# A change to a kernel

A Trainium2 kernel in raw Bass. Each change is traced through the code before it is run; then its result is given, and at the end why.

## The inputs

From the reference program:

~~~python
kernel_name = 'mk_dlrm_tower_d1_rec_r8_dc2d2c'
~~~

The reference program's inputs, by name, type and shape:

~~~text
r_dense: float32 [512, 128]
ids: int32 [512, 26]
tbl_0: float32 [1250, 128]
tbl_1: float32 [125000, 128]
tbl_2: float32 [1250, 128]
tbl_3: float32 [1250, 128]
tbl_4: float32 [1000, 128]
tbl_5: float32 [1250, 128]
tbl_6: float32 [1250, 128]
tbl_7: float32 [1000, 128]
tbl_8: float32 [1000, 128]
tbl_9: float32 [1250, 128]
tbl_10: float32 [1250, 128]
tbl_11: float32 [1000, 128]
tbl_12: float32 [1000, 128]
tbl_13: float32 [12500, 128]
tbl_14: float32 [1250, 128]
tbl_15: float32 [1000, 128]
tbl_16: float32 [1250, 128]
tbl_17: float32 [1250, 128]
tbl_18: float32 [1250, 128]
tbl_19: float32 [12500, 128]
tbl_20: float32 [1000, 128]
tbl_21: float32 [1000, 128]
tbl_22: float32 [1000, 128]
tbl_23: float32 [12500, 128]
tbl_24: float32 [1250, 128]
tbl_25: float32 [1000, 128]
W_top1: float32 [479, 512]
b_top1: float32 [512]
W_top2: float32 [512, 256]
b_top2: float32 [256]
W_top3: float32 [256, 1]
~~~

## The kernel

This version passes the check below.

~~~python
from contextlib import ExitStack
import concourse.bass as bass
from concourse import mybir
VOCABS = [1250, 125000, 1250, 1250, 1000, 1250, 1250, 1000, 1000, 1250, 1250, 1000, 1000, 12500, 1250, 1000,
          1250, 1250, 1250, 12500, 1000, 1000, 1000, 12500, 1250, 1000]
P = 128
B = 512
F = len(VOCABS)
HOT = [4, 7, 8, 11]
GATHERED = [f for f in range(F) if f not in HOT]
NH, NG = len(HOT), len(GATHERED)
V = F + 1
KH = 8
HP = VOCABS[HOT[0]] // KH
HALF = 64
TILE = 2 * HALF
TILES = B // TILE
HALVES = B // HALF
SLOT_HALVES = 4
CHUNKS = HALF * NG // P
PIECES = 4
PS = HALF // PIECES
GROUP = 4
GROUPS = PS // GROUP
QUAD = 32
SLOTS = (F + 3) // 4
H1, H2 = 512, 256
N1, N2 = H1 // P, H2 // P
BANK = 512
def program(nc, table, ids, row_base, dense_t, hot_table, hot_ids, hot_rows, w1_pairs, w1_dense, b1, w2, b2, w3, y):
    f32, f32r, i32, u32 = mybir.dt.float32, mybir.dt.float32r, mybir.dt.int32, mybir.dt.uint32
    ALU = mybir.AluOpType
    ACT = mybir.ActivationFunctionType
    with ExitStack() as ctx:
        def sb(name, shape, dt=f32):
            return ctx.enter_context(nc.sbuf_tensor(name, shape, dt))
        def ps(name, shape):
            return ctx.enter_context(nc.psum_tensor(name, shape, f32))
        def sem(name):
            return ctx.enter_context(nc.semaphore(name))
        ids_sb = sb("ids_sb", [P, HALVES, CHUNKS], i32)
        base_sb = sb("base_sb", [P, CHUNKS], i32)
        rows = sb("rows", [P, SLOT_HALVES, CHUNKS], i32)
        next_rows = sb("next_rows", [P, SLOT_HALVES, CHUNKS], i32)
        gathered = sb("gathered", [P, SLOT_HALVES, CHUNKS, P])
        ident = sb("ident", [P, P])
        hot_sb = sb("hot_sb", [HP, NH, KH, P])
        hot_high = sb("hot_high", [HP, NH, KH, P], f32r)
        hot_low = sb("hot_low", [HP, NH, KH, P], f32r)
        hot_ids_sb = sb("hot_ids_sb", [HP, NH, B], i32)
        hot_rows_sb = sb("hot_rows_sb", [HP, KH])
        onehot = sb("onehot", [HP, 2, KH, B], f32r)
        extra = sb("extra", [P, NH + 1, B])
        vecs = sb("vecs", [P, 2, HALF, QUAD])
        pairs = sb("pairs", [P, SLOTS, TILE])
        w1p_sb = sb("w1p_sb", [P, SLOTS, H1])
        w1d_sb = sb("w1d_sb", [P, H1])
        b1_sb = sb("b1_sb", [P, N1])
        w2_sb = sb("w2_sb", [P, N1, H2])
        b2_sb = sb("b2_sb", [P, N2])
        w3_sb = sb("w3_sb", [P, N2])
        h1_sb = sb("h1_sb", [P, N1, TILE])
        h2_sb = sb("h2_sb", [P, N2, TILE])
        y_sb = sb("y_sb", [1, B])
        turned = ps("turned", [P, PIECES, BANK])
        dots = ps("dots", [P, 2, GROUPS, P])
        spare = ps("spare", [P, 2, BANK])
        h1_ps = [spare[:, 0, 0:TILE], spare[:, 0, TILE:2 * TILE], spare[:, 1, 0:TILE], turned[:, 3, 0:TILE]]
        h2_ps = turned[:, 0:N2, 0:TILE]
        y_ps = turned[0:1, N2, 0:TILE]
        ids_in = sem("ids_in")
        base_in = sem("base_in")
        dense_in = sem("dense_in")
        hot_in = [sem(f"hot_in{f}") for f in range(NH)]
        hot_ids_in = [sem(f"hot_ids_in{f}") for f in range(NH)]
        hot_rows_in = sem("hot_rows_in")
        w1_in = sem("w1_in")
        w2_in = sem("w2_in")
        ident_zero = sem("ident_zero")
        ident_ready = sem("ident_ready")
        half_begun = sem("half_begun")
        rows_ready = sem("rows_ready")
        next_ready = sem("next_ready")
        landed = [sem(f"landed{c}") for c in range(SLOT_HALVES * CHUNKS)]
        ids_ready = sem("ids_ready")
        high_ready = sem("high_ready")
        low_ready = sem("low_ready")
        onehot_ready = sem("onehot_ready")
        found_ready = sem("found_ready")
        found_out = sem("found_out")
        turned_ready = sem("turned_ready")
        vecs_dve = sem("vecs_dve")
        vecs_act = sem("vecs_act")
        extra_cols = sem("extra_cols")
        dots_ready = sem("dots_ready")
        pad_zero = sem("pad_zero")
        pairs_dve = sem("pairs_dve")
        pairs_act = sem("pairs_act")
        h1_low = sem("h1_low")
        h1_mid = sem("h1_mid")
        pairs_free = sem("pairs_free")
        h1_dve = sem("h1_dve")
        h1_act = sem("h1_act")
        h2_sum = sem("h2_sum")
        h2_dve = sem("h2_dve")
        h2_act = sem("h2_act")
        y_sum = sem("y_sum")
        y_ready = sem("y_ready")
        stored = sem("stored")
        def piece_parts(k):
            lo, hi = k * PS * NG, (k + 1) * PS * NG
            whole, some = [], []
            for c in range(lo // P, -(-hi // P)):
                a, b = max(lo - c * P, 0), min(hi - c * P, P)
                if (a, b) == (0, P):
                    whole.append((c, a, b, c * P - lo))
                    continue
                if a == QUAD and b > 2 * QUAD:
                    some.append((c, a, 2 * QUAD, c * P + a - lo))
                    a = 2 * QUAD
                some.append((c, a, b, c * P + a - lo))
            return whole, some
        def evacuate(copy, half, k):
            src = turned[:, k, 0:PS * NG].rearrange("p (s f) -> p s f", f=NG)
            return copy(vecs[:, half, k * PS:(k + 1) * PS, 0:NG], src)
        def spread(copy, half, k, quads):
            for j in quads:
                for q in range(4):
                    n = (F - q + 3) // 4
                    s0 = half * HALF + k * PS + j
                    cols = dots[QUAD * j:QUAD * j + F, k % 2, :, V * j + 1 + q:V * j + 1 + q + 4 * (n - 1) + 1:4]
                    dst = pairs[QUAD * q:QUAD * q + F, 0:n, s0:s0 + PS - GROUP + 1:GROUP]
                    last = copy(dst, cols.rearrange("p g t -> p t g"))
            return last
        block = ctx.enter_context(nc.Block())
        @block.sync
        def _(sp):
            sp.dma_start(ids_sb[:, :, :], ids).then_inc(ids_in, 16)
            for f in range(NH):
                sp.dma_start(hot_sb[:, f, :, :], hot_table[:, f, :, :]).then_inc(hot_in[f], 16)
            sp.dma_start(extra[:, NH, :], dense_t).then_inc(dense_in, 16)
            sp.dma_start(w1p_sb[:, :, :], w1_pairs).then_inc(w1_in, 16)
            sp.dma_start(w1d_sb[:, :], w1_dense).then_inc(w1_in, 16)
            sp.dma_start(w2_sb[:, :, :], w2).then_inc(w2_in, 16)
            sp.wait_ge(next_ready, 1)
            for h in range(SLOT_HALVES):
                sp.wait_ge(turned_ready, PIECES * (h + 1))
                sp.wait_ge(rows_ready, 16 * (h + 1))
                sp.dma_start(rows[:, h, :], next_rows[:, h, :]).then_inc(rows_ready, 16)
            sp.wait_ge(y_ready, TILES)
            sp.dma_start(y, y_sb[:, :]).then_inc(stored, 16)
            sp.wait_ge(stored, 16)
        @block.gpsimd
        def _(pool):
            nc.gpsimd.memset(ident[:, :], 0.0).then_inc(ident_zero, 1)
            pool.wait_ge(ident_zero, 1)
            nc.gpsimd.affine_select(out=ident[:, :], in_=ident[:, :], compare_op=ALU.not_equal, fill=1.0,
                                    base=0, pattern=[[-1, P]], channel_multiplier=1).then_inc(ident_ready, 1)
            nc.gpsimd.memset(vecs[:, :, :, V:QUAD], 0.0).then_inc(pad_zero, 1)
            nc.gpsimd.memset(pairs[:, :, :], 0.0).then_inc(pairs_free, 1)
            with pool.Fori(0, TILES // 2) as u:
                for h in range(SLOT_HALVES):
                    pool.wait_ge(rows_ready, 16 * (h + 1) * u + 16)
                    pool.sem_inc(half_begun, 1)
                    for c in range(CHUNKS):
                        nc.gpsimd.indirect_dma_start(
                            gathered[:, h, c, :], None, table,
                            bass.IndirectOffsetOnAxis(rows[:, h, c:c + 1].bitcast(u32), 0),
                        ).then_inc(landed[h * CHUNKS + c], 16)
        @block.tensor
        def _(pe):
            def transposes(u, v, half, k):
                def one(c, a, b, col):
                    return nc.tensor.transpose(turned[:, k, col:col + b - a], gathered[a:b, 2 * v + half, c, :],
                                               ident[a:b, a:b])
                whole, some = piece_parts(k)
                for part in some[:1] + some[-1:] + whole:
                    pe.wait_ge(landed[(2 * v + half) * CHUNKS + part[0]], 16 * u + 16)
                    if part in whole:
                        one(*part)
                for part in some:
                    last = one(*part)
                last.then_inc(turned_ready, 1)
            def dot_products(t, half, k):
                n = 8 * t + 4 * half + k
                pe.wait_ge((vecs_dve, vecs_act)[k % 2], 4 * t + 2 * half + k // 2 + 1)
                if 4 * half + k >= 2:
                    pe.wait_ge(pairs_dve, n - 1)
                    pe.wait_ge(pairs_act, n - 1)
                for g in range(GROUPS):
                    at = k * PS + g * GROUP
                    group = vecs[:, half, at:at + GROUP, :]
                    last = nc.tensor.matmul(dots[:, k % 2, g, 0:GROUP * V], group.rearrange("p s v -> p (s v)"),
                                            group[:, :, 0:V], start=True, stop=True)
                last.then_inc(dots_ready, 1)
            def one_hot_lookups():
                for f in range(NH):
                    pe.wait_ge(high_ready, f + 1)
                    pe.wait_ge(low_ready, f + 1)
                    if f >= 2:
                        pe.wait_ge(found_out, f - 1)
                    for k in range(KH):
                        pe.wait_ge(onehot_ready, KH * f + k + 1)
                        for part in (hot_high, hot_low):
                            last = nc.tensor.matmul(spare[:, f % 2, :], part[:, f, k, :], onehot[:, f % 2, k, :],
                                                    start=k == 0 and part is hot_high,
                                                    stop=k == KH - 1 and part is hot_low)
                    last.then_inc(found_ready, 1)
            def mlp(t):
                dense = vecs[:, :, :, F].rearrange("p h s -> p (h s)")
                def dense_share(i):
                    nc.tensor.matmul(h1_ps[i], w1d_sb[:, i * P:(i + 1) * P], dense, start=True, stop=False)
                for i in (0, 2, 3):
                    dense_share(i)
                pe.wait_ge(pairs_dve, 8 * t + 8)
                pe.wait_ge(pairs_act, 8 * t + 8)
                for i in range(N1):
                    if i == 1:
                        dense_share(i)
                    for s in range(SLOTS):
                        last = nc.tensor.matmul(h1_ps[i], w1p_sb[:, s, i * P:(i + 1) * P], pairs[:, s, :],
                                                start=False, stop=s == SLOTS - 1)
                    if i:
                        last.then_inc((h1_low, h1_mid, pairs_free)[i - 1], 1)
                for i in range(N1):
                    if i == 0:
                        pe.wait_ge(h1_dve, 2 * t + 1)
                    if i == 2:
                        pe.wait_ge(h1_dve, 2 * t + 2)
                    if i == 3:
                        pe.wait_ge(h1_act, t + 1)
                    for o in range(N2):
                        last = nc.tensor.matmul(h2_ps[:, o, :], w2_sb[:, i, o * P:(o + 1) * P],
                                                h1_sb[:, i, :], start=i == 0, stop=i == N1 - 1)
                        if i == N1 - 1:
                            last.then_inc(h2_sum, 1)
                pe.wait_ge(h2_dve, t + 1)
                pe.wait_ge(h2_act, t + 1)
                for o in range(N2):
                    last = nc.tensor.matmul(y_ps, w3_sb[:, o:o + 1], h2_sb[:, o, :],
                                            start=o == 0, stop=o == N2 - 1)
                last.then_inc(y_sum, 1)
                pe.wait_ge(y_ready, t + 1)
            def half_tile(t, u, v, half):
                transposes(u, v, half, 0)
                for k in range(1, PIECES):
                    late = half == 1 and k == PIECES - 1
                    if not late:
                        transposes(u, v, half, k)
                    if k == 1 and half == 0:
                        pe.wait_ge(extra_cols, t + 1)
                    dot_products(t, half, k - 1)
                    if late:
                        transposes(u, v, half, k)
                dot_products(t, half, PIECES - 1)
            one_hot_lookups()
            pe.wait_ge(ident_ready, 1)
            pe.wait_ge(pad_zero, 1)
            pe.wait_ge(found_out, NH)
            pe.wait_ge(w1_in, 32)
            pe.wait_ge(w2_in, 64)
            with pe.Fori(0, TILES // 2) as u:
                for v in range(2):
                    t = 2 * u + v
                    half_tile(t, u, v, 0)
                    half_tile(t, u, v, 1)
                    mlp(t)
        @block.vector
        def _(dve):
            copy = nc.vector.tensor_copy
            def half_tile(t, half):
                def vectors(k):
                    dve.wait_ge(turned_ready, 8 * t + 4 * half + k + 1)
                    evacuate(copy, half, k).then_inc(vecs_dve, 1)
                def products(k):
                    dve.wait_ge(dots_ready, 8 * t + 4 * half + k + 1)
                    spread(copy, half, k, (0, 1)).then_inc(pairs_dve, 1)
                vectors(0)
                if half == 0:
                    dve.wait_ge(pairs_free, t + 1)
                products(0)
                vectors(2)
                products(1)
                products(2)
                products(PIECES - 1)
            def mlp(t):
                def relu(i):
                    return nc.vector.tensor_scalar(h1_sb[:, i, :], h1_ps[i], b1_sb[:, i:i + 1], 0.0,
                                                   ALU.add, ALU.max)
                dve.wait_ge(h1_low, t + 1)
                relu(0)
                relu(1).then_inc(h1_dve, 1)
                dve.wait_ge(h1_mid, t + 1)
                relu(2).then_inc(h1_dve, 1)
                dve.wait_ge(h2_sum, N2 * t + 1)
                nc.vector.tensor_scalar(h2_sb[:, 0, :], h2_ps[:, 0, :], b2_sb[:, 0:1], 0.0,
                                        ALU.add, ALU.max).then_inc(h2_dve, 1)
                dve.wait_ge(y_sum, t + 1)
                copy(y_sb[0:1, bass.ds(t * TILE, TILE)], y_ps).then_inc(y_ready, 1)
            dve.wait_ge(ids_in, 16)
            dve.wait_ge(base_in, 16)
            base_all = base_sb[:, :].unsqueeze(1).to_broadcast([P, SLOT_HALVES, CHUNKS])
            nc.vector.tensor_tensor(rows[:, :, :], ids_sb[:, 0:SLOT_HALVES, :], base_all,
                                    ALU.add).then_inc(rows_ready, 16)
            nc.vector.tensor_tensor(next_rows[:, :, :], ids_sb[:, SLOT_HALVES:HALVES, :], base_all,
                                    ALU.add).then_inc(next_ready, 1)
            dve.wait_ge(hot_rows_in, 16)
            for f in range(NH):
                dve.wait_ge(high_ready, f + 1)
                nc.vector.tensor_tensor(hot_low[:, f, :, :], hot_sb[:, f, :, :], hot_high[:, f, :, :].bitcast(f32),
                                        ALU.subtract).then_inc(low_ready, 1)
                dve.wait_ge(ids_ready, f + 1)
                if f >= 2:
                    dve.wait_ge(found_ready, f - 1)
                for k in range(KH):
                    nc.vector.tensor_scalar(onehot[:, f % 2, k, :], turned[0:HP, f, :], hot_rows_sb[:, k:k + 1],
                                            None, ALU.is_equal).then_inc(onehot_ready, 1)
            dve.wait_ge(w2_in, 64)
            with dve.Fori(0, TILES // 2) as u:
                for v in range(2):
                    half_tile(2 * u + v, 0)
                    half_tile(2 * u + v, 1)
                    mlp(2 * u + v)
        @block.scalar
        def _(act):
            def copy(dst, src):
                return nc.scalar.activation(dst, src, ACT.Copy)
            act.dma_start(base_sb[:, :], row_base).then_inc(base_in, 16)
            for f in range(NH):
                act.dma_start(hot_ids_sb[:, f, :], hot_ids[f:f + 1, :].to_broadcast([HP, B])
                              ).then_inc(hot_ids_in[f], 16)
                if f == 0:
                    act.dma_start(hot_rows_sb[:, :], hot_rows).then_inc(hot_rows_in, 16)
            act.dma_start(b1_sb[:, :], b1).then_inc(w2_in, 16)
            act.dma_start(b2_sb[:, :], b2).then_inc(w2_in, 16)
            act.dma_start(w3_sb[:, :], w3).then_inc(w2_in, 16)
            def half_tile(t, half):
                def vectors(k):
                    act.wait_ge(turned_ready, 8 * t + 4 * half + k + 1)
                    evacuate(copy, half, k).then_inc(vecs_act, 1)
                def products(k):
                    act.wait_ge(dots_ready, 8 * t + 4 * half + k + 1)
                    spread(copy, half, k, (2, 3)).then_inc(pairs_act, 1)
                if half == 0:
                    act.wait_ge(pairs_free, t + 1)
                    copy(vecs[:, :, :, NG:V].rearrange("p h s v -> p v (h s)"),
                         extra[:, :, bass.ds(t * TILE, TILE)]).then_inc(extra_cols, 1)
                vectors(1)
                products(0)
                products(1)
                vectors(3)
                products(2)
                products(PIECES - 1)
            def mlp(t):
                act.wait_ge(pairs_free, t + 2)
                nc.scalar.activation(h1_sb[:, 3, :], h1_ps[3], ACT.Relu, bias=b1_sb[:, 3:4]).then_inc(h1_act, 1)
                act.wait_ge(h2_sum, N2 * t + 2)
                nc.scalar.activation(h2_sb[:, 1, :], h2_ps[:, 1, :], ACT.Relu,
                                     bias=b2_sb[:, 1:2]).then_inc(h2_act, 1)
            for f in range(NH):
                act.wait_ge(hot_in[f], 16)
                copy(hot_high[:, f, :, :], hot_sb[:, f, :, :]).then_inc(high_ready, 1)
                act.wait_ge(hot_ids_in[f], 16)
                copy(turned[0:HP, f, :], hot_ids_sb[:, f, :]).then_inc(ids_ready, 1)
            for f in range(NH):
                act.wait_ge(found_ready, f + 1)
                copy(extra[:, f, :], spare[:, f % 2, :]).then_inc(found_out, 1)
            act.wait_ge(found_out, NH)
            act.wait_ge(dense_in, 16)
            act.wait_ge(w2_in, 64)
            with act.Fori(0, TILES) as t:
                half_tile(t, 0)
                half_tile(t, 1)
                mlp(t)
def kernel(**inputs):
    import numpy as np
    import concourse.bacc as bacc
    from concourse.bass_utils import run_bass_kernel_spmd
    x = {name: np.asarray(a) for name, a in inputs.items()}
    def chunked(a):
        return np.ascontiguousarray(a.reshape(-1, CHUNKS, P).transpose(2, 0, 1))
    first = np.cumsum([0] + [VOCABS[f] for f in GATHERED[:-1]]).astype(np.int32)
    w1 = x["W_top1"]
    ref_number = [f + 1 for f in GATHERED + HOT] + [0]
    pair_row = {pair: r for r, pair in enumerate(zip(*np.triu_indices(V, k=1)))}
    w1_pairs = np.zeros((P, SLOTS, H1), w1.dtype)
    for m in range(1, V):
        for n in range(m):
            r = pair_row[tuple(sorted((ref_number[n], ref_number[m])))]
            w1_pairs[QUAD * ((m - 1) % 4) + n, (m - 1) // 4] = w1[r]
    n_pairs = V * F // 2
    arrays = {
        "table": np.concatenate([x[f"tbl_{f}"] for f in GATHERED]),
        "ids": chunked(x["ids"][:, GATHERED]),
        "row_base": chunked(np.tile(first, (HALF, 1)))[:, 0, :],
        "dense_t": np.ascontiguousarray(x["r_dense"].T),
        "hot_table": np.ascontiguousarray(
            np.stack([x[f"tbl_{f}"].reshape(HP, KH, P) for f in HOT], axis=1)),
        "hot_ids": np.ascontiguousarray(x["ids"][:, HOT].T),
        "hot_rows": np.arange(HP * KH, dtype=np.float32).reshape(HP, KH),
        "w1_pairs": w1_pairs,
        "w1_dense": np.ascontiguousarray(w1[n_pairs:]),
        "b1": np.ascontiguousarray(x["b_top1"].reshape(N1, P).T),
        "w2": np.ascontiguousarray(x["W_top2"].reshape(N1, P, H2).transpose(1, 0, 2)),
        "b2": np.ascontiguousarray(x["b_top2"].reshape(N2, P).T),
        "w3": np.ascontiguousarray(x["W_top3"].reshape(N2, P).T),
    }
    nc = bacc.Bacc("TRN2", target_bir_lowering=False, num_devices=1)
    aps = [nc.dram_tensor(name, a.shape, mybir.dt.from_np(a.dtype), kind="ExternalInput").ap()
           for name, a in arrays.items()]
    y = nc.dram_tensor("y", (1, B), mybir.dt.float32, kind="ExternalOutput").ap()
    program(nc, *aps, y)
    r = run_bass_kernel_spmd(nc, [arrays], core_ids=[0])
    return r.results[0]["y"].reshape(B, 1)
~~~

## The check

Each version is built for the chip and then run in the instruction-level simulator with its race detector on. The run must end, and the outputs must be finite and agree with the reference within bounds. A version can fail by a data race, a semaphore race, a deadlock, NaN or inf, wrong values, a read of memory that it has not written, or a refusal by the build. The simulator fills memory that was never written with NaN and refuses most reads of bytes that still belong to an earlier tile.

## Change 1, to the kernel above

~~~diff
--- before.py
+++ after.py
@@ -16,7 +16,6 @@
 TILE = 2 * HALF
 TILES = B // TILE
 HALVES = B // HALF
-SLOT_HALVES = 4
 CHUNKS = HALF * NG // P
 PIECES = 4
 PS = HALF // PIECES
@@ -40,9 +39,9 @@
             return ctx.enter_context(nc.semaphore(name))
         ids_sb = sb("ids_sb", [P, HALVES, CHUNKS], i32)
         base_sb = sb("base_sb", [P, CHUNKS], i32)
-        rows = sb("rows", [P, SLOT_HALVES, CHUNKS], i32)
-        next_rows = sb("next_rows", [P, SLOT_HALVES, CHUNKS], i32)
-        gathered = sb("gathered", [P, SLOT_HALVES, CHUNKS, P])
+        all_rows = sb("all_rows", [P, HALVES, CHUNKS], i32)
+        rows = sb("rows", [P, 2, CHUNKS], i32)
+        gathered = sb("gathered", [P, 2, CHUNKS, P])
         ident = sb("ident", [P, P])
         hot_sb = sb("hot_sb", [HP, NH, KH, P])
         hot_high = sb("hot_high", [HP, NH, KH, P], f32r)
@@ -65,9 +64,10 @@
         turned = ps("turned", [P, PIECES, BANK])
         dots = ps("dots", [P, 2, GROUPS, P])
         spare = ps("spare", [P, 2, BANK])
-        h1_ps = [spare[:, 0, 0:TILE], spare[:, 0, TILE:2 * TILE], spare[:, 1, 0:TILE], turned[:, 3, 0:TILE]]
-        h2_ps = turned[:, 0:N2, 0:TILE]
-        y_ps = turned[0:1, N2, 0:TILE]
+        h1_ps = [spare[:, i // 2, i % 2 * TILE:(i % 2 + 1) * TILE] for i in range(N1)]
+        h2_ps = [spare[:, o, 2 * TILE:3 * TILE] for o in range(N2)]
+        y_ps = spare[0:1, 0, 3 * TILE:4 * TILE]
+        hot_ids_ps = [dots[0:HP, i, :, :].rearrange("p g c -> p (g c)") for i in range(2)]
         ids_in = sem("ids_in")
         base_in = sem("base_in")
         dense_in = sem("dense_in")
@@ -79,9 +79,9 @@
         ident_zero = sem("ident_zero")
         ident_ready = sem("ident_ready")
         half_begun = sem("half_begun")
+        rows_found = sem("rows_found")
         rows_ready = sem("rows_ready")
-        next_ready = sem("next_ready")
-        landed = [sem(f"landed{c}") for c in range(SLOT_HALVES * CHUNKS)]
+        landed = [sem(f"landed{c}") for c in range(2 * CHUNKS)]
         ids_ready = sem("ids_ready")
         high_ready = sem("high_ready")
         low_ready = sem("low_ready")
@@ -97,7 +97,6 @@
         pairs_dve = sem("pairs_dve")
         pairs_act = sem("pairs_act")
         h1_low = sem("h1_low")
-        h1_mid = sem("h1_mid")
         pairs_free = sem("pairs_free")
         h1_dve = sem("h1_dve")
         h1_act = sem("h1_act")
@@ -105,7 +104,7 @@
         h2_dve = sem("h2_dve")
         h2_act = sem("h2_act")
         y_sum = sem("y_sum")
-        y_ready = sem("y_ready")
+        y_out = sem("y_out")
         stored = sem("stored")
         def piece_parts(k):
             lo, hi = k * PS * NG, (k + 1) * PS * NG
@@ -120,34 +119,43 @@
                     a = 2 * QUAD
                 some.append((c, a, b, c * P + a - lo))
             return whole, some
-        def evacuate(copy, half, k):
+        def evacuate(copy, m):
+            half, k = divmod(m, PIECES)
             src = turned[:, k, 0:PS * NG].rearrange("p (s f) -> p s f", f=NG)
             return copy(vecs[:, half, k * PS:(k + 1) * PS, 0:NG], src)
-        def spread(copy, half, k, quads):
+        def spread(copy, m, quads):
             for j in quads:
                 for q in range(4):
                     n = (F - q + 3) // 4
-                    s0 = half * HALF + k * PS + j
-                    cols = dots[QUAD * j:QUAD * j + F, k % 2, :, V * j + 1 + q:V * j + 1 + q + 4 * (n - 1) + 1:4]
+                    s0 = m * PS + j
+                    cols = dots[QUAD * j:QUAD * j + F, m % 2, :, V * j + 1 + q:V * j + 1 + q + 4 * (n - 1) + 1:4]
                     dst = pairs[QUAD * q:QUAD * q + F, 0:n, s0:s0 + PS - GROUP + 1:GROUP]
                     last = copy(dst, cols.rearrange("p g t -> p t g"))
             return last
         block = ctx.enter_context(nc.Block())
         @block.sync
         def _(sp):
+            def hot_ids_load(f):
+                sp.dma_start(hot_ids_sb[:, f, :], hot_ids[f:f + 1, :].to_broadcast([HP, B])
+                             ).then_inc(hot_ids_in[f], 16)
             sp.dma_start(ids_sb[:, :, :], ids).then_inc(ids_in, 16)
             for f in range(NH):
                 sp.dma_start(hot_sb[:, f, :, :], hot_table[:, f, :, :]).then_inc(hot_in[f], 16)
+                if f + 1 < NH:
+                    hot_ids_load(f + 1)
             sp.dma_start(extra[:, NH, :], dense_t).then_inc(dense_in, 16)
             sp.dma_start(w1p_sb[:, :, :], w1_pairs).then_inc(w1_in, 16)
             sp.dma_start(w1d_sb[:, :], w1_dense).then_inc(w1_in, 16)
             sp.dma_start(w2_sb[:, :, :], w2).then_inc(w2_in, 16)
-            sp.wait_ge(next_ready, 1)
-            for h in range(SLOT_HALVES):
-                sp.wait_ge(turned_ready, PIECES * (h + 1))
-                sp.wait_ge(rows_ready, 16 * (h + 1))
-                sp.dma_start(rows[:, h, :], next_rows[:, h, :]).then_inc(rows_ready, 16)
-            sp.wait_ge(y_ready, TILES)
+            sp.dma_start(b1_sb[:, :], b1).then_inc(w2_in, 16)
+            sp.dma_start(b2_sb[:, :], b2).then_inc(w2_in, 16)
+            sp.dma_start(w3_sb[:, :], w3).then_inc(w2_in, 16)
+            sp.wait_ge(rows_found, 1)
+            for h in range(2, HALVES):
+                sp.wait_ge(turned_ready, 4 * h - 4)
+                sp.wait_ge(rows_ready, 16 * (h - 1))
+                sp.dma_start(rows[:, h % 2, :], all_rows[:, h, :]).then_inc(rows_ready, 16)
+            sp.wait_ge(y_out, TILES + 1)
             sp.dma_start(y, y_sb[:, :]).then_inc(stored, 16)
             sp.wait_ge(stored, 16)
         @block.gpsimd
@@ -158,154 +166,143 @@
                                     base=0, pattern=[[-1, P]], channel_multiplier=1).then_inc(ident_ready, 1)
             nc.gpsimd.memset(vecs[:, :, :, V:QUAD], 0.0).then_inc(pad_zero, 1)
             nc.gpsimd.memset(pairs[:, :, :], 0.0).then_inc(pairs_free, 1)
-            with pool.Fori(0, TILES // 2) as u:
-                for h in range(SLOT_HALVES):
-                    pool.wait_ge(rows_ready, 16 * (h + 1) * u + 16)
+            def gather(half):
+                for c in range(CHUNKS):
+                    nc.gpsimd.indirect_dma_start(
+                        gathered[:, half, c, :], None, table,
+                        bass.IndirectOffsetOnAxis(rows[:, half, c:c + 1].bitcast(u32), 0),
+                    ).then_inc(landed[half * CHUNKS + c], 16)
+            pool.wait_ge(rows_ready, 16)
+            gather(0)
+            gather(1)
+            with pool.Fori(1, TILES) as t:
+                for half in range(2):
+                    pool.wait_ge(rows_ready, 32 * t + 16 * half)
                     pool.sem_inc(half_begun, 1)
-                    for c in range(CHUNKS):
-                        nc.gpsimd.indirect_dma_start(
-                            gathered[:, h, c, :], None, table,
-                            bass.IndirectOffsetOnAxis(rows[:, h, c:c + 1].bitcast(u32), 0),
-                        ).then_inc(landed[h * CHUNKS + c], 16)
+                    gather(half)
         @block.tensor
         def _(pe):
-            def transposes(u, v, half, k):
+            def look_up(f):
+                pe.wait_ge(high_ready, f + 1)
+                pe.wait_ge(low_ready, f + 1)
+                if f >= 2:
+                    pe.wait_ge(found_out, f - 1)
+                for k in range(KH):
+                    pe.wait_ge(onehot_ready, KH * f + k + 1)
+                    for part in (hot_high, hot_low):
+                        last = nc.tensor.matmul(spare[:, f % 2, :], part[:, f, k, :], onehot[:, f % 2, k, :],
+                                                start=k == 0 and part is hot_high,
+                                                stop=k == KH - 1 and part is hot_low)
+                last.then_inc(found_ready, 1)
+            def transposes(t, m):
+                half, k = divmod(m, PIECES)
                 def one(c, a, b, col):
-                    return nc.tensor.transpose(turned[:, k, col:col + b - a], gathered[a:b, 2 * v + half, c, :],
+                    return nc.tensor.transpose(turned[:, k, col:col + b - a], gathered[a:b, half, c, :],
                                                ident[a:b, a:b])
                 whole, some = piece_parts(k)
                 for part in some[:1] + some[-1:] + whole:
-                    pe.wait_ge(landed[(2 * v + half) * CHUNKS + part[0]], 16 * u + 16)
+                    pe.wait_ge(landed[half * CHUNKS + part[0]], 16 * t + 16)
                     if part in whole:
                         one(*part)
                 for part in some:
                     last = one(*part)
                 last.then_inc(turned_ready, 1)
-            def dot_products(t, half, k):
-                n = 8 * t + 4 * half + k
-                pe.wait_ge((vecs_dve, vecs_act)[k % 2], 4 * t + 2 * half + k // 2 + 1)
-                if 4 * half + k >= 2:
-                    pe.wait_ge(pairs_dve, n - 1)
-                    pe.wait_ge(pairs_act, n - 1)
+            def dot_products(t, m):
+                pe.wait_ge((vecs_dve, vecs_act)[m % 2], 4 * t + m // 2 + 1)
+                if m >= 2:
+                    pe.wait_ge(pairs_dve, 8 * t + m - 1)
+                    pe.wait_ge(pairs_act, 8 * t + m - 1)
+                half, k = divmod(m, PIECES)
                 for g in range(GROUPS):
                     at = k * PS + g * GROUP
                     group = vecs[:, half, at:at + GROUP, :]
-                    last = nc.tensor.matmul(dots[:, k % 2, g, 0:GROUP * V], group.rearrange("p s v -> p (s v)"),
+                    last = nc.tensor.matmul(dots[:, m % 2, g, 0:GROUP * V], group.rearrange("p s v -> p (s v)"),
                                             group[:, :, 0:V], start=True, stop=True)
                 last.then_inc(dots_ready, 1)
-            def one_hot_lookups():
-                for f in range(NH):
-                    pe.wait_ge(high_ready, f + 1)
-                    pe.wait_ge(low_ready, f + 1)
-                    if f >= 2:
-                        pe.wait_ge(found_out, f - 1)
-                    for k in range(KH):
-                        pe.wait_ge(onehot_ready, KH * f + k + 1)
-                        for part in (hot_high, hot_low):
-                            last = nc.tensor.matmul(spare[:, f % 2, :], part[:, f, k, :], onehot[:, f % 2, k, :],
-                                                    start=k == 0 and part is hot_high,
-                                                    stop=k == KH - 1 and part is hot_low)
-                    last.then_inc(found_ready, 1)
-            def mlp(t):
-                dense = vecs[:, :, :, F].rearrange("p h s -> p (h s)")
+            def mlp(t, between=lambda m: None):
+                dense = extra[:, NH, bass.ds(t * TILE, TILE)]
                 def dense_share(i):
                     nc.tensor.matmul(h1_ps[i], w1d_sb[:, i * P:(i + 1) * P], dense, start=True, stop=False)
-                for i in (0, 2, 3):
-                    dense_share(i)
+                pe.wait_ge(y_out, t + 1)
+                dense_share(0)
+                dense_share(2)
                 pe.wait_ge(pairs_dve, 8 * t + 8)
                 pe.wait_ge(pairs_act, 8 * t + 8)
                 for i in range(N1):
-                    if i == 1:
+                    if i % 2:
                         dense_share(i)
                     for s in range(SLOTS):
                         last = nc.tensor.matmul(h1_ps[i], w1p_sb[:, s, i * P:(i + 1) * P], pairs[:, s, :],
                                                 start=False, stop=s == SLOTS - 1)
-                    if i:
-                        last.then_inc((h1_low, h1_mid, pairs_free)[i - 1], 1)
-                for i in range(N1):
-                    if i == 0:
-                        pe.wait_ge(h1_dve, 2 * t + 1)
-                    if i == 2:
-                        pe.wait_ge(h1_dve, 2 * t + 2)
-                    if i == 3:
-                        pe.wait_ge(h1_act, t + 1)
-                    for o in range(N2):
-                        last = nc.tensor.matmul(h2_ps[:, o, :], w2_sb[:, i, o * P:(o + 1) * P],
+                    if i % 2:
+                        last.then_inc((h1_low, pairs_free)[i // 2], 1)
+                between(2)
+                pe.wait_ge(h1_dve, t + 1)
+                pe.wait_ge(h1_act, t + 1)
+                for o in range(N2):
+                    for i in range(N1):
+                        last = nc.tensor.matmul(h2_ps[o], w2_sb[:, i, o * P:(o + 1) * P],
                                                 h1_sb[:, i, :], start=i == 0, stop=i == N1 - 1)
-                        if i == N1 - 1:
-                            last.then_inc(h2_sum, 1)
+                    last.then_inc(h2_sum, 1)
+                between(3)
                 pe.wait_ge(h2_dve, t + 1)
                 pe.wait_ge(h2_act, t + 1)
                 for o in range(N2):
                     last = nc.tensor.matmul(y_ps, w3_sb[:, o:o + 1], h2_sb[:, o, :],
                                             start=o == 0, stop=o == N2 - 1)
                 last.then_inc(y_sum, 1)
-                pe.wait_ge(y_ready, t + 1)
-            def half_tile(t, u, v, half):
-                transposes(u, v, half, 0)
-                for k in range(1, PIECES):
-                    late = half == 1 and k == PIECES - 1
-                    if not late:
-                        transposes(u, v, half, k)
-                    if k == 1 and half == 0:
-                        pe.wait_ge(extra_cols, t + 1)
-                    dot_products(t, half, k - 1)
-                    if late:
-                        transposes(u, v, half, k)
-                dot_products(t, half, PIECES - 1)
-            one_hot_lookups()
             pe.wait_ge(ident_ready, 1)
+            look_up(0)
+            look_up(1)
+            for m in range(PIECES):
+                transposes(0, m)
+            look_up(2)
+            look_up(3)
             pe.wait_ge(pad_zero, 1)
             pe.wait_ge(found_out, NH)
             pe.wait_ge(w1_in, 32)
             pe.wait_ge(w2_in, 64)
-            with pe.Fori(0, TILES // 2) as u:
-                for v in range(2):
-                    t = 2 * u + v
-                    half_tile(t, u, v, 0)
-                    half_tile(t, u, v, 1)
-                    mlp(t)
+            with pe.Fori(0, TILES - 1) as t:
+                pe.wait_ge(extra_cols, t + 1)
+                for m in range(2 * PIECES):
+                    if 4 <= m + 2 < 8:
+                        transposes(t, m + 2)
+                    if m + 2 >= 8:
+                        transposes(t + 1, m + 2 - 8)
+                    dot_products(t, m)
+                mlp(t, lambda m: transposes(t + 1, m))
+            t = TILES - 1
+            pe.wait_ge(extra_cols, t + 1)
+            for m in range(2 * PIECES):
+                if 4 <= m + 2 < 7:
+                    transposes(t, m + 2)
+                if m == 6:
+                    transposes(t, 7)
+                dot_products(t, m)
+            mlp(t)
         @block.vector
         def _(dve):
             copy = nc.vector.tensor_copy
-            def half_tile(t, half):
-                def vectors(k):
-                    dve.wait_ge(turned_ready, 8 * t + 4 * half + k + 1)
-                    evacuate(copy, half, k).then_inc(vecs_dve, 1)
-                def products(k):
-                    dve.wait_ge(dots_ready, 8 * t + 4 * half + k + 1)
-                    spread(copy, half, k, (0, 1)).then_inc(pairs_dve, 1)
-                vectors(0)
-                if half == 0:
-                    dve.wait_ge(pairs_free, t + 1)
-                products(0)
-                vectors(2)
-                products(1)
-                products(2)
-                products(PIECES - 1)
-            def mlp(t):
-                def relu(i):
-                    return nc.vector.tensor_scalar(h1_sb[:, i, :], h1_ps[i], b1_sb[:, i:i + 1], 0.0,
+            def vectors(t, m):
+                dve.wait_ge(turned_ready, 8 * t + m + 1)
+                evacuate(copy, m).then_inc(vecs_dve, 1)
+            def products(t, m):
+                dve.wait_ge(dots_ready, 8 * t + m + 1)
+                spread(copy, m, (0, 1)).then_inc(pairs_dve, 1)
+            def mlp(t, last_tile=False):
+                dve.wait_ge(h1_low, t + 1)
+                for i in (0, 1):
+                    last = nc.vector.tensor_scalar(h1_sb[:, i, :], h1_ps[i], b1_sb[:, i:i + 1], 0.0,
                                                    ALU.add, ALU.max)
-                dve.wait_ge(h1_low, t + 1)
-                relu(0)
-                relu(1).then_inc(h1_dve, 1)
-                dve.wait_ge(h1_mid, t + 1)
-                relu(2).then_inc(h1_dve, 1)
+                last.then_inc(h1_dve, 1)
+                if not last_tile:
+                    vectors(t + 1, 2)
                 dve.wait_ge(h2_sum, N2 * t + 1)
-                nc.vector.tensor_scalar(h2_sb[:, 0, :], h2_ps[:, 0, :], b2_sb[:, 0:1], 0.0,
+                nc.vector.tensor_scalar(h2_sb[:, 0, :], h2_ps[0], b2_sb[:, 0:1], 0.0,
                                         ALU.add, ALU.max).then_inc(h2_dve, 1)
                 dve.wait_ge(y_sum, t + 1)
-                copy(y_sb[0:1, bass.ds(t * TILE, TILE)], y_ps).then_inc(y_ready, 1)
-            dve.wait_ge(ids_in, 16)
-            dve.wait_ge(base_in, 16)
-            base_all = base_sb[:, :].unsqueeze(1).to_broadcast([P, SLOT_HALVES, CHUNKS])
-            nc.vector.tensor_tensor(rows[:, :, :], ids_sb[:, 0:SLOT_HALVES, :], base_all,
-                                    ALU.add).then_inc(rows_ready, 16)
-            nc.vector.tensor_tensor(next_rows[:, :, :], ids_sb[:, SLOT_HALVES:HALVES, :], base_all,
-                                    ALU.add).then_inc(next_ready, 1)
-            dve.wait_ge(hot_rows_in, 16)
-            for f in range(NH):
+                copy(y_sb[0:1, bass.ds(t * TILE, TILE)], y_ps).then_inc(y_out, 1)
+            def look_up(f):
                 dve.wait_ge(high_ready, f + 1)
                 nc.vector.tensor_tensor(hot_low[:, f, :, :], hot_sb[:, f, :, :], hot_high[:, f, :, :].bitcast(f32),
                                         ALU.subtract).then_inc(low_ready, 1)
@@ -313,65 +310,118 @@
                 if f >= 2:
                     dve.wait_ge(found_ready, f - 1)
                 for k in range(KH):
-                    nc.vector.tensor_scalar(onehot[:, f % 2, k, :], turned[0:HP, f, :], hot_rows_sb[:, k:k + 1],
+                    nc.vector.tensor_scalar(onehot[:, f % 2, k, :], hot_ids_ps[f % 2], hot_rows_sb[:, k:k + 1],
                                             None, ALU.is_equal).then_inc(onehot_ready, 1)
+            nc.vector.memset(y_sb[:, :], 0.0).then_inc(y_out, 1)
+            dve.wait_ge(ids_in, 16)
+            dve.wait_ge(base_in, 16)
+            base_all = base_sb[:, :].unsqueeze(1).to_broadcast([P, HALVES, CHUNKS])
+            nc.vector.tensor_tensor(rows[:, :, :], ids_sb[:, 0:2, :], base_all[:, 0:2, :],
+                                    ALU.add).then_inc(rows_ready, 16)
+            nc.vector.tensor_tensor(all_rows[:, :, :], ids_sb[:, :, :], base_all, ALU.add).then_inc(rows_found, 1)
+            dve.wait_ge(hot_rows_in, 16)
+            look_up(0)
+            look_up(1)
+            look_up(2)
+            vectors(0, 0)
+            vectors(0, 2)
+            look_up(3)
             dve.wait_ge(w2_in, 64)
-            with dve.Fori(0, TILES // 2) as u:
-                for v in range(2):
-                    half_tile(2 * u + v, 0)
-                    half_tile(2 * u + v, 1)
-                    mlp(2 * u + v)
+            with dve.Fori(0, TILES - 1) as t:
+                dve.wait_ge(pairs_free, t + 1)
+                products(t, 0)
+                products(t, 1)
+                vectors(t, 4)
+                products(t, 2)
+                products(t, 3)
+                vectors(t, 6)
+                products(t, 4)
+                products(t, 5)
+                vectors(t + 1, 0)
+                products(t, 6)
+                products(t, 7)
+                mlp(t)
+            t = TILES - 1
+            dve.wait_ge(pairs_free, t + 1)
+            for m in range(2 * PIECES):
+                products(t, m)
+                if m in (1, 3):
+                    vectors(t, m + 3)
+            mlp(t, last_tile=True)
         @block.scalar
         def _(act):
             def copy(dst, src):
                 return nc.scalar.activation(dst, src, ACT.Copy)
-            act.dma_start(base_sb[:, :], row_base).then_inc(base_in, 16)
-            for f in range(NH):
-                act.dma_start(hot_ids_sb[:, f, :], hot_ids[f:f + 1, :].to_broadcast([HP, B])
-                              ).then_inc(hot_ids_in[f], 16)
-                if f == 0:
-                    act.dma_start(hot_rows_sb[:, :], hot_rows).then_inc(hot_rows_in, 16)
-            act.dma_start(b1_sb[:, :], b1).then_inc(w2_in, 16)
-            act.dma_start(b2_sb[:, :], b2).then_inc(w2_in, 16)
-            act.dma_start(w3_sb[:, :], w3).then_inc(w2_in, 16)
-            def half_tile(t, half):
-                def vectors(k):
-                    act.wait_ge(turned_ready, 8 * t + 4 * half + k + 1)
-                    evacuate(copy, half, k).then_inc(vecs_act, 1)
-                def products(k):
-                    act.wait_ge(dots_ready, 8 * t + 4 * half + k + 1)
-                    spread(copy, half, k, (2, 3)).then_inc(pairs_act, 1)
-                if half == 0:
-                    act.wait_ge(pairs_free, t + 1)
-                    copy(vecs[:, :, :, NG:V].rearrange("p h s v -> p v (h s)"),
-                         extra[:, :, bass.ds(t * TILE, TILE)]).then_inc(extra_cols, 1)
-                vectors(1)
-                products(0)
-                products(1)
-                vectors(3)
-                products(2)
-                products(PIECES - 1)
-            def mlp(t):
+            def vectors(t, m):
+                act.wait_ge(turned_ready, 8 * t + m + 1)
+                evacuate(copy, m).then_inc(vecs_act, 1)
+            def products(t, m):
+                act.wait_ge(dots_ready, 8 * t + m + 1)
+                spread(copy, m, (2, 3)).then_inc(pairs_act, 1)
+            def not_gathered(t):
+                copy(vecs[:, :, :, NG:V].rearrange("p h s v -> p v (h s)"),
+                     extra[:, :, bass.ds(t * TILE, TILE)]).then_inc(extra_cols, 1)
+            def mlp(t, last_tile=False):
                 act.wait_ge(pairs_free, t + 2)
-                nc.scalar.activation(h1_sb[:, 3, :], h1_ps[3], ACT.Relu, bias=b1_sb[:, 3:4]).then_inc(h1_act, 1)
+                for i in (2, 3):
+                    last = nc.scalar.activation(h1_sb[:, i, :], h1_ps[i], ACT.Relu, bias=b1_sb[:, i:i + 1])
+                last.then_inc(h1_act, 1)
                 act.wait_ge(h2_sum, N2 * t + 2)
-                nc.scalar.activation(h2_sb[:, 1, :], h2_ps[:, 1, :], ACT.Relu,
-                                     bias=b2_sb[:, 1:2]).then_inc(h2_act, 1)
-            for f in range(NH):
+                nc.scalar.activation(h2_sb[:, 1, :], h2_ps[1], ACT.Relu, bias=b2_sb[:, 1:2]).then_inc(h2_act, 1)
+                if not last_tile:
+                    vectors(t + 1, 3)
+            def split_table(f):
                 act.wait_ge(hot_in[f], 16)
                 copy(hot_high[:, f, :, :], hot_sb[:, f, :, :]).then_inc(high_ready, 1)
+            def place_ids(f):
                 act.wait_ge(hot_ids_in[f], 16)
-                copy(turned[0:HP, f, :], hot_ids_sb[:, f, :]).then_inc(ids_ready, 1)
-            for f in range(NH):
+                if f >= 2:
+                    act.wait_ge(onehot_ready, KH * (f - 1))
+                copy(hot_ids_ps[f % 2], hot_ids_sb[:, f, :]).then_inc(ids_ready, 1)
+            def keep_found(f):
                 act.wait_ge(found_ready, f + 1)
                 copy(extra[:, f, :], spare[:, f % 2, :]).then_inc(found_out, 1)
+            act.dma_start(base_sb[:, :], row_base).then_inc(base_in, 16)
+            act.dma_start(hot_ids_sb[:, 0, :], hot_ids[0:1, :].to_broadcast([HP, B])).then_inc(hot_ids_in[0], 16)
+            act.dma_start(hot_rows_sb[:, :], hot_rows).then_inc(hot_rows_in, 16)
+            place_ids(0)
+            split_table(0)
+            place_ids(1)
+            split_table(1)
+            split_table(2)
+            split_table(3)
+            keep_found(0)
+            place_ids(2)
+            keep_found(1)
+            place_ids(3)
+            vectors(0, 1)
+            vectors(0, 3)
+            keep_found(2)
+            keep_found(3)
             act.wait_ge(found_out, NH)
             act.wait_ge(dense_in, 16)
+            not_gathered(0)
             act.wait_ge(w2_in, 64)
-            with act.Fori(0, TILES) as t:
-                half_tile(t, 0)
-                half_tile(t, 1)
+            with act.Fori(0, TILES - 1) as t:
+                products(t, 0)
+                products(t, 1)
+                products(t, 2)
+                vectors(t, 5)
+                products(t, 3)
+                products(t, 4)
+                vectors(t, 7)
+                products(t, 5)
+                products(t, 6)
+                vectors(t + 1, 1)
+                products(t, 7)
+                not_gathered(t + 1)
                 mlp(t)
+            t = TILES - 1
+            for m in range(2 * PIECES):
+                products(t, m)
+                if m in (2, 5):
+                    vectors(t, m + 3 if m == 2 else 7)
+            mlp(t, last_tile=True)
 def kernel(**inputs):
     import numpy as np
     import concourse.bacc as bacc
~~~

### Trace

**Step 1, the hunks.**
- Constants: `SLOT_HALVES` goes. TILES=4, HALVES=8, CHUNKS=11, NG=22, V=27, PS=16, HP=125.
- SBUF: `rows`, `gathered` shrink to two halves; `all_rows` [P,8,11] is new.
- PSUM: `h1_ps`, `h2_ps`, `y_ps` all move into `spare`; `hot_ids_ps` is a view of `dots`.
- Semaphores: `rows_found`, `y_out` arrive; `next_ready`, `h1_mid`, `y_ready` go; 22 `landed`.
- Helpers: `evacuate` and `spread` take m=0..7.
- SP: more loads, and a row refill for h=2..7.
- Pool: gathers for tile 0 in front, `Fori(1, TILES)` after.
- PE: lookups interleaved with transposes, tile t+1 transposed inside tile t, last tile peeled.
- DVE and ACT: reordered to match; ACT loses `act.wait_ge(pairs_free, t + 1)`; `mlp` reads dense from `extra`.

**Step 2, rows and gathers.** DVE brings `rows_ready` to 16. SP at h=2 waits `turned_ready` 4 and `rows_ready` 16, giving 32; h=3 waits 8 and 32, giving 48; h=7 waits 24 and 96, giving 112. Pool at t=1 waits 32, then 48; at t=3, 96, then 112, which are h=6 and h=7. Can a gather overwrite a half still being read? Refill h=2t waits `turned_ready` 8t-4, which is all four pieces of half 0 of tile t-1. Pieces wait for chunks 0,1,2 / 2,3,4,5 / 5,6,7,8 / 8,9,10, so all 11 have landed by then. `all_rows` is guarded by `rows_found`.

**Step 3, the transposed banks.** PE emits m=0..3 of tile 0, then in trip t m=4,5,6,7 of t and 0,1,2,3 of t+1, so `turned_ready` equals 8t+m+1 in order. Piece (t,4) reuses bank 0 before `dot_products(t,2)`; `dot_products(t,0)` had waited `vecs_dve >= 4t+1`. Piece (t,7) follows dot 2, but bank 3 was last filled by piece 3: dot 3 waits `vecs_act >= 4t+2`, and (t,7) is emitted at trip m=5, after dot 3. Pieces (t+1,0..3) follow dots 4, 5, 6, 7 in the same way. The last tile emits 4,5,6 at trips m=2,3,4 and 7 at m=6, same counts.

**Step 4, `vecs` and dense.** Does `not_gathered(t + 1)` overwrite columns 22..26 while PE reads them? It follows `products(t, 7)`, which waits `dots_ready` 8t+8; every dot of tile t is over. `mlp` now reads `extra[:, NH, bass.ds(t * TILE, TILE)]`, whose load is ordered through `act.wait_ge(dense_in, 16)`, then `extra_cols`, which PE waits for. `act.wait_ge(found_out, NH)` still covers ACT's own writes to `extra`.

**Step 5, `spare` and the accumulate bits.** The Trainium skill says a first matmul clears the written bits of its whole bank over the quadrants it writes. Bank 0: `dense_share(0)`, then group 0 runs to its end before `dense_share(1)` clears. Bank 1: group 2 ends before `dense_share(3)`. Each h2 group now finishes all i before the next o, and y comes after both. No open sum is lost.

Bank collisions: DVE reads bank 0 after `h1_low` while PE fills bank 1. PE returns to bank 0 only after `h1_dve` and `h1_act`. DVE reads h2 in bank 0 while PE writes h2 in bank 1; y waits for `h2_dve` and `h2_act`. The next `mlp` waits `y_out >= t+1`, where the memset counts one and copy t-1 makes t+1. These are ordered, and the `y_sb` memset precedes the first copy through PE's wait.

**Step 6, prelude.** `hot_ids_ps[f % 2]` is 125 partitions of one bank. `place_ids(2)` waits `onehot_ready` 8, `place_ids(3)` waits 16, so DVE has finished each bank. `look_up(2)` on DVE waits `ids_ready` 3 and `found_ready` 1. PE's `look_up(2)` waits `found_out` 1, `look_up(3)` waits 2, both given before ACT stops at `vectors(0, 1)`. PE transposes between lookups 1 and 2, so DVE's `vectors(0, 0)` and `vectors(0, 2)` are met, then `look_up(3)` runs. No cycle appears.

**Step 7, liveness in the loop.** DVE: products 0,1, vectors 4, products 2,3, vectors 6, products 4,5, vectors (t+1,0), products 6,7. ACT: 0,1,2, vectors 5, 3,4, vectors 7, 5,6, vectors (t+1,1), 7. PE emits each transpose two pieces ahead, and dot m needs only products m-2. In `mlp`, `between(2)` precedes the wait for h1 and `between(3)` the wait for `h2_dve`, so vectors (t+1,2) and (t+1,3) are met. The peeled tile also goes through.

**Step 8, the removed ACT wait on `pairs_free`.** Pool runs `memset(vecs...)` with `pad_zero`, then `memset(pairs[:, :, :], 0.0).then_inc(pairs_free, 1)`. ACT formerly waited for that before its first write to `pairs`. What orders `products(0, 0)` on ACT now? It waits `dots_ready >= 1`. That dot waits `pad_zero`, `found_out`, `extra_cols` and `vecs_dve`; none follows the pairs memset. DVE waits `pairs_free >= 1` before its own `products(0, 0)`, and PE sees that through `pairs_dve` only at dot 2. So ACT's pieces 2 and later are ordered; pieces 0 and 1 are not by this path. For t>=1, ACT's `pairs_free, t + 2` in the preceding `mlp` covers it.

**Step 9, could Pool's queue close it?** Pool issues the gathers after that memset; `landed` leads to transposes, then dots. That chain needs the memset finished when a later gather is issued. The Trainium skill's GPSIMD page says consecutive Pool instructions are no barrier between the eight cores, and that completion gates only what waits on the instruction's semaphore. Descriptors come from a pair of cores, and before the first gathers Pool waits for nothing that shows the zeros written. The code keeps such waits elsewhere: `pool.wait_ge(ident_zero, 1)` between a memset and its reader. By the printed lines, the memset and ACT's writes to `pairs` in pieces 0 and 1 of tile 0 have no semaphore between them.

In time the memset ends early, so values would come out right; only an ordering check would see it.

**Step 10, weighing.** All counts, banks and accumulate groups hold. The one open place is ACT's first two `spread` calls of tile 0 against Pool's memset of `pairs`, a write against a write. If the detector takes Pool's issue order as completion, the version passes; otherwise it reports a data race there. The forecast leans towards the race, with real doubt.

Verdict before the run: it fails with a data race (chance of passing: 45 in 100).

### Result

The version failed with a data race.

~~~text
RaceCondition: Single-core race (core 0)
WRITE(pairs) without proper synchronization with prior op WRITE(pairs) which is Pool instruction #9, but this WRITE is only synchronized with Pool instructions through #8.
Prior Instruction I-97 :  PL Memset out=[dt.float32@pairs_set:[[896, 128], [1, 896]]] mode=Const constant=0  update:S[pairs_free]++1
Current Instruction I-1061 : ACT Activation wait:S[dots_ready]>=R[Activation_tmp_1058] out=[dt.float32@pairs_set+2:[[896, 26], [128, 7], [4, 4]]] in=[dt.float32@dots_set+65591:[[1024, 26], [4, 7], [128, 4]], 0, 1, 0] func=ActivationFunctionType.Copy 
Prior Instruction Traceback:
  File
~~~

## Trying a fix

Step 8 found this fault. I-97, Pool instruction #9, is the `pairs` memset that increments `pairs_free`. I-1061 is ACT's 26-partition `spread` copy, which waits only for `dots_ready`; ACT is synchronized through #8. It needs `pairs_free >= 1` before its first `products`.

~~~diff
--- before.py
+++ after.py
@@ -403,4 +403,5 @@
             not_gathered(0)
             act.wait_ge(w2_in, 64)
+            act.wait_ge(pairs_free, 1)
             with act.Fori(0, TILES - 1) as t:
                 products(t, 0)
~~~

The added wait orders every ACT write to `pairs` after Pool's memset. Later tiles keep `pairs_free, t + 2` in `mlp`. The memset depends on nothing from ACT, so no deadlock arises, and PE's next increment follows ACT's pieces of tile 0, hence also this wait. The recounted banks, row refills and `vecs` columns show no second fault; one hidden behind the first stays the main risk. Chance of passing: 88 in 100.

The patched version passed the check.

The run confirms that the one wait cures the fault and that no second one stood behind it under this check; the patched version was not run on a chip. It gives up only the overlap of ACT's pieces 0 and 1 of tile 0 with Pool's memset of `pairs`, and takes back no other part of the change. DVE already waits for `pairs_free`, so no other place needs mending.

## Why change 1 failed

The deciding rule is the message's: a write must be synchronized with the prior overlapping write. Before the change, `act.wait_ge(pairs_free, t + 1)` in ACT's `half_tile` gave that order, at t=0 from the memset's own completion.

No semaphore printed orders the two writes; a late memset would zero products already stored. The gathers issued behind it are no completion signal to the detector: ACT's chain of waits runs through them, and the message still has it synchronized only through #8. Lost values are, in time, unlikely (not run).

The trace in hindsight. The forecast was right. Step 8 decided it, and Step 9 rightly refused to count the later gathers as completion, which the message confirms with "through #8".

Step 9's remark "In time the memset ends early, so values would come out right" was a guess about timing that no run shows. Step 10's doubt about the detector is settled by the result.

To carry over. When a change removes an engine's wait on an initialising memset, follow the remaining waits back to an increment that shows that memset complete for the first trip; another engine's wait orders the write only if the writer's own chain of waits runs through it, and an increment of the instruction before the memset does not order the write.
